# A change to a kernel

A Trainium2 kernel in Tile for eight cores. Each change is traced through the code before it is run; then its result is given, and at the end why.

## The inputs

From the reference program:

~~~python
kernel_name = 'mk_macaron_d1_jaxref_r8_6e2d94'
~~~

The reference program's inputs, by name, type and shape, before any split over the cores:

~~~text
L0_attn_x: bfloat16 [1, 2048, 128]
L0_attn_norm1_w: bfloat16 [128]
L0_attn_norm1_b: bfloat16 [128]
L0_attn_norm2_w: bfloat16 [128]
L0_attn_norm2_b: bfloat16 [128]
L0_attn_wq: bfloat16 [128, 128]
L0_attn_wk: bfloat16 [128, 128]
L0_attn_wv: bfloat16 [128, 128]
L0_attn_wo: bfloat16 [128, 128]
L0_attn_w1: bfloat16 [512, 128]
L0_attn_b1: bfloat16 [512]
L0_attn_w2: bfloat16 [128, 512]
L0_attn_b2: bfloat16 [128]
L0_attn_ls1: bfloat16 [128]
L0_attn_ls2: bfloat16 [128]
L0_ffn_Wr: bfloat16 [128, 8]
L0_ffn_Wu: bfloat16 [7, 128, 512]
L0_ffn_Wg: bfloat16 [7, 128, 512]
L0_ffn_Wd: bfloat16 [7, 512, 128]
L0_ffn_Wu_s: bfloat16 [128, 512]
L0_ffn_Wg_s: bfloat16 [128, 512]
L0_ffn_Wd_s: bfloat16 [512, 128]
~~~

## The kernel

This version passes the check below.

~~~python
import numpy as np
import concourse.bass as bass
import concourse.tile as tile
from concourse import mybir
from concourse.kernels.custom_comms.mesh import tile_mesh_allgather_device
F = mybir.dt.float32
B = mybir.dt.bfloat16
H = mybir.dt.float16
I32 = mybir.dt.int32
ACT = mybir.ActivationFunctionType
OP = mybir.AluOpType
AX = mybir.AxisListType
EPS = 1e-5
WINDOW = 125
CAP = 64
NS = 7 * CAP
RT8 = float(np.sqrt(8.0))
def input_shard_spec():
    return {"L0_attn_x": (None, ("core_a", "core_b", "hbm"), None)}
def _consts():
    import ml_dtypes
    i = np.arange(128)
    ident = np.eye(128)
    ustrict = (i[:, None] < i[None, :]).astype(np.float64)
    rm = np.zeros((128, 128))
    for e in range(128):
        j = e % 8
        if j < 4:
            rm[e + 4, e] = -1.0
        else:
            rm[e - 4, e] = 1.0
    own = ((i[None, :] - i[:, None] >= 0) & (i[None, :] - i[:, None] < WINDOW)).astype(np.float64)
    prev = ((i[None, :] + 128 - i[:, None]) < WINDOW).astype(np.float64)
    hd = i // 8
    before = (hd // 4) * 4 + (hd % 4 + 3) % 4
    bdrot = (hd[:, None] == before[None, :]).astype(np.float64)
    c1 = np.concatenate([ident, ustrict], 1).astype(ml_dtypes.bfloat16)
    qm = ((i[:, None] % 32) // 8 == np.arange(4)[None, :]).astype(np.float64)
    even = (qm[:, 0] + qm[:, 2])[:, None]
    c0, n0 = 75.0 * RT8 / 8.0, -1.02 / 8.0
    odd = 1.0 - even
    cf = np.concatenate([i[:, None], qm, even, odd, c0 * even, c0 * odd, n0 * even, n0 * odd, 0 * even + 1e-12], 1).astype(np.float32)
    c2 = np.concatenate([rm, own, prev, bdrot, bdrot * odd.T * n0 * n0, bdrot * even.T * n0 * n0], 1).astype(ml_dtypes.bfloat16)
    inv = 1.0 / 10000.0 ** (np.arange(0, 8, 2) / 8.0)
    tab = np.zeros((8, 128, 642), np.float64)
    tabh = np.zeros((8, 128, 256), np.float64)
    for c in range(8):
        t = np.arange(256) + c * 256
        f = t[None, :] * inv[i % 4][:, None]
        fh = (t[None, 0:128] - 128) * inv[i % 4][:, None]
        tabh[c] = np.concatenate([np.cos(fh), np.sin(fh)], 1)
        tab[c, :, 0:256] = np.cos(f)
        tab[c, :, 256:512] = np.sin(f)
        tab[c, :, 512:640] = prev * (1.0 if c > 0 else 0.0)
        tab[c, :, 640:642] = 1.0 if c > 0 else 0.0
    return c1, c2, cf, tab.astype(np.float16), tabh.astype(np.float16)
class K:
    pass
def rsqrt(k, out, v, eps):
    k.nc.vector.tensor_scalar(out, v, eps, None, OP.add)
    k.nc.gpsimd.tensor_tensor(out, out, k.mhalf[:, 0:out.shape[1]], OP.pow)
def early_stats(k, src):
    nc = k.nc
    nc.vector.bn_stats(k.st[:, 1, :], src)
    nc.vector.bn_aggr(k.mv[:, 1, :], k.st[:, 1, :])
    rsqrt(k, k.r[:, 1:2], k.mv[:, 1, 1:2], EPS)
class Warm:
    def __init__(self, k):
        self.k, self.t = k, k.pp.tile([128, 512], F, name="warm", tag="a")
    def __call__(self, n):
        for _ in range(n):
            self.k.nc.tensor.matmul(self.t[:, 0:128], lhsT=self.k.ones[:], rhs=self.k.ones[:], start=True, stop=True)
class Acc:
    def __init__(self, nc):
        self.nc, self.start = nc, True
    def __call__(self, out, lhsT, rhs, stop=False):
        self.nc.tensor.matmul(out, lhsT=lhsT, rhs=rhs, start=self.start, stop=stop, skip_group_check=True)
        self.start = False
def moe(k, src, last, hooks, warm):
    nc, tc, wp, pp, dp = k.nc, k.tc, k.wp, k.pp, k.dp
    sfx = "_m2" if last else "_m1"
    def hook(n):
        if n in hooks:
            hooks[n]()
    st, mv, r = k.st, k.mv, k.r
    z = dp.tile([128, 2, 128], B, name="z" + sfx)
    m = dp.tile([128, 2], F, name="m" + sfx)
    mb = m[:].unsqueeze(2).broadcast_to([128, 2, 8])
    oh = dp.tile([128, 2, 8], B, name="oh" + sfx)
    def stats(b):
        nc.vector.bn_stats(st[:, b, :], src[:, b, :])
        nc.vector.bn_aggr(mv[:, b, :], st[:, b, :])
    def onehot():
        nc.vector.reduce_max(m[:], L[:], axis=AX.X)
        nc.vector.tensor_tensor(oh[:], L[:], mb, OP.is_ge)
    def zn(b):
        nc.vector.tensor_scalar(z[:, b, :], k.x2p[b] if last else src[:, b, :], mv[:, b, 0:1], r[:, b:b + 1], OP.subtract, OP.mult)
    def zt(b):
        nc.tensor.transpose(zp[:, b * 128:(b + 1) * 128], z[:, b, :], k.ident)
    zp = pp.tile([128, 256], B, name="zp", tag="b")
    R = pp.tile([128, 2, 8], F, name="R", tag="b")
    nc.tensor.matmul(R[:], lhsT=k.ones[0:1, :], rhs=k.base[0:1, 0:2, :], start=True, stop=False)
    if last:
        L = k.L
        onehot()
        zn(1)
        nc.vector.bn_stats(st[:, 0, :], k.x2p[0])
        nc.scalar.copy(src[:, 0, :], k.x2p[0])
    else:
        tp = pp.tile([128, 256], B, name="tpb", tag="b")
        xT = dp.tile([128, 256], B, name="xTb")
        for b in range(2):
            nc.tensor.transpose(tp[:, b * 128:(b + 1) * 128], src[:, b, :], k.ident)
        warm(4)
        stats(0)
        stats(1)
        rsqrt(k, r[:], mv[:, :, 1], EPS)
        hook("router")
        nc.vector.tensor_copy(xT[:], tp[:])
        L = pp.tile([128, 2, 8], F, name="L", tag="b")
        for b in range(2):
            nc.tensor.matmul(L[:, b, :], lhsT=xT[:, b * 128:(b + 1) * 128], rhs=k.Wr_hi[:], start=True, stop=False)
            nc.tensor.matmul(L[:, b, :], lhsT=xT[:, b * 128:(b + 1) * 128], rhs=k.Wr_lo[:], start=False, stop=True)
        warm(3)
        onehot()
    nc.tensor.matmul(R[:], lhsT=k.ustrict, rhs=oh[:], start=False, stop=False)
    nc.tensor.matmul(R[:, 1, :], lhsT=k.ones[:], rhs=oh[:, 0, :], start=False, stop=True)
    acc = pp.tile([128, 2, 128], F, name="acc", tag="b")
    add = Acc(nc)
    tok = (lambda b: slice(b, None, 2)) if last else (lambda b: slice(b * 128, (b + 1) * 128))
    def srcadd(b):
        if last:
            for q in range(2):
                add.start = b == 0
                add(acc[64 * q:64 * q + 64, b, :], k.ident_f[:, b::2], src[:, q, :])
        else:
            add(acc[:, b, :], k.ident, src[:, b, :])
    if last:
        zt(1)
    warm(8 if last else 3)
    srcadd(0)
    srcadd(1)
    sl = dp.tile([128, 2, 8], F, name="sl" + sfx)
    slot = dp.tile([128, 2], F, name="slot" + sfx)
    ta = dp.tile([128, 2, 8], F, name="ta" + sfx)
    tb = dp.tile([128, 2, 8], F, name="tb" + sfx)
    P = dp.tile([128, 2, NS], B, name="P" + sfx)
    slot_h = dp.tile([128, 2], H, name="sloth" + sfx)
    zT = dp.tile([128, 256], B, name="zT" + sfx)
    srow = pp.tile([128, 256], F, name="srow", tag="b")
    xg = [pp.tile([128, w], F, name="xg", tag="b") for w in (4 * CAP, 3 * CAP)]
    xs = dp.tile([128, NS], B, name="xs" + sfx)
    def pm(lo, hi):
        for b in range(2):
            nc.vector.tensor_scalar(P[:, b, lo:hi], k.iota_h[:, lo:hi], slot[:, b:b + 1], None, OP.is_equal)
    def gather(i):
        lo, hi = ((0, 4 * CAP), (4 * CAP, NS))[i]
        for b in range(2):
            nc.tensor.matmul(xg[i][:], lhsT=z[:, b, :], rhs=P[:, b, lo:hi], start=(b == 0), stop=(b == 1))
    if last:
        nc.vector.tensor_tensor(sl[:], oh[:], R[:], OP.mult)
        nc.vector.bn_aggr(mv[:, 0, :], st[:, 0, :])
        nc.vector.tensor_reduce(slot[:], sl[:], axis=AX.X, op=OP.add)
        rsqrt(k, r[:, 0:1], mv[:, 0, 1:2], EPS)
        nc.vector.tensor_tensor(ta[:], mb, L[:], OP.subtract)
        warm(1)
        pm(0, 4 * CAP)
        zn(0)
        zt(0)
    else:
        zn(0)
        zt(0)
        nc.vector.tensor_tensor(sl[:], oh[:], R[:], OP.mult)
        zn(1)
        zt(1)
        warm(4)
        nc.vector.tensor_reduce(slot[:], sl[:], axis=AX.X, op=OP.add)
        nc.vector.tensor_tensor(ta[:], mb, L[:], OP.subtract)
        pm(0, 4 * CAP)
    nc.scalar.copy(zT[:], zp[:])
    gather(0)
    pm(4 * CAP, NS)
    gather(1)
    nc.vector.tensor_copy(slot_h[:], slot[:])
    nc.gpsimd.tensor_tensor(ta[:], ta[:], r[:].unsqueeze(2).broadcast_to([128, 2, 8]), OP.mult)
    nc.scalar.copy(xs[:, 0:4 * CAP], xg[0][:])
    nc.scalar.activation(tb[:], ta[:], ACT.Tanh, scale=0.5)
    nc.vector.tensor_copy(xs[:, 4 * CAP:], xg[1][:])
    hs = dp.tile([128, 4, 256], B, name="hs" + sfx)
    tiles = {}
    def shA(cc):
        ag, au = tiles["s", cc] = [pp.tile([128, 512], F, name="a", tag="a") for _ in range(2)]
        for a, W in ((ag, k.Wg_s), (au, k.Wu_s)):
            for c in range(2):
                nc.tensor.matmul(a[:, c * 256:(c + 1) * 256], lhsT=W[:, 2 * cc + c::4], rhs=zT[:], start=True, stop=True)
    def shS(cc):
        ag, au = tiles["s", cc]
        s = dp.tile([128, 512], B, name="s" + sfx, tag="s", bufs=3)
        nc.scalar.activation(s[:], ag[:], ACT.Silu)
        nc.vector.scalar_tensor_tensor(hs[:, 2 * cc:2 * cc + 2, :].rearrange("p c t -> p (c t)"), s[:], 0.5, au[:], OP.mult, OP.mult)
    shA(0)
    nc.gpsimd.tensor_scalar(ta[:], tb[:], 1.0, None, OP.add)
    nc.gpsimd.tensor_scalar(tb[:], tb[:], -1.0, 1.0, OP.mult, OP.add)
    nc.vector.reciprocal(ta[:], ta[:])
    nc.gpsimd.tensor_tensor(ta[:], ta[:], tb[:], OP.mult)
    shS(0)
    shA(1)
    for b in range(2):
        nc.tensor.matmul(srow[:, b * 128:(b + 1) * 128], lhsT=slot_h[:, b:b + 1].broadcast_to([128, 128]), rhs=k.ident, start=True, stop=True)
    p = dp.tile([128, 2], F, name="p" + sfx)
    nc.vector.tensor_reduce(p[:], ta[:], axis=AX.X, op=OP.add)
    ph = dp.tile([128, 2], H, name="ph" + sfx)
    shS(1)
    with nc.allow_low_precision(reason="weight of a bf16 operand"):
        nc.vector.reciprocal(ph[:], p[:])
    srow_h = dp.tile([128, 256], H, name="srowh" + sfx)
    nc.scalar.copy(srow_h[:], srow[:])
    PT = dp.tile([128, 4, 256], B, name="PT" + sfx)
    y = dp.tile([128, 4, 128], B, name="y" + sfx)
    ps = dp.tile([128, 4], F, name="psl" + sfx)
    pq = pp.tile([128, 4], F, name="pq", tag="b")
    yps = [pp.tile([128, 2, 128], F, name="yp", tag="b") for _ in range(2)]
    hts = {}
    NE = (2, 2, 2, 1)
    if last:
        k.oh2 = oh
    else:
        k.oh1 = oh
    def eA(g):
        ag, au = tiles["e", g] = [pp.tile([128, 512], F, name="a", tag="a") for _ in range(2)]
        for a, W in ((ag, k.Wg), (au, k.Wu)):
            for i in range(NE[g]):
                e = 2 * g + i
                for c in range(4):
                    o = (i * 4 + c) * CAP
                    nc.tensor.matmul(a[:, o:o + CAP], lhsT=W[:, e, c::4], rhs=xs[:, e * CAP:(e + 1) * CAP], start=True, stop=True)
    def eS(g):
        (ag, au), w = tiles["e", g], NE[g] * CAP
        s = dp.tile([128, 512], B, name="s" + sfx, tag="s", bufs=3)
        nc.scalar.activation(s[:, 0:4 * w], ag[:, 0:4 * w], ACT.Silu)
        h = hts[g] = dp.tile([128, 512], B, name="h" + sfx, tag="h", bufs=3)
        nc.vector.tensor_tensor(h[:, 0:4 * w], s[:, 0:4 * w], au[:, 0:4 * w], OP.mult)
    def eD(g):
        for i in range(NE[g]):
            for c in range(4):
                o = (i * 4 + c) * CAP
                nc.tensor.matmul(yps[g % 2][i * CAP:(i + 1) * CAP, g // 2, :], lhsT=hts[g][:, o:o + CAP], rhs=k.Wd[:, 2 * g + i, c, :], start=(c == 0), stop=(c == 3))
    def eY(g):
        w = NE[g] * CAP
        if not last and g > 1:
            nc.vector.tensor_scalar(y[0:w, g, :], yps[g % 2][0:w, g // 2, :], ps[0:w, g:g + 1], None, OP.mult)
            return
        nc.scalar.activation(y[0:w, g, :], yps[g % 2][0:w, g // 2, :], ACT.Copy, scale=ps[0:w, g:g + 1])
    def eC(g):
        w = NE[g] * CAP
        for b in range(2):
            add(acc[:, b, :], PT[0:w, g, tok(b)], y[0:w, g, :], stop=(g == 3))
    def ePT(g):
        w = NE[g] * CAP
        eng = nc.vector if g == 3 or g == 0 and not last else nc.gpsimd
        eng.tensor_scalar(PT[0:w, g, :], srow_h[0:w, :], float(g * 128), k.iota_p[0:w, 0:1], OP.subtract, OP.is_equal)
    def shD(cs):
        for b in range(2):
            for c in cs:
                add(acc[:, b, :], hs[:, c, tok(b)], k.Wd_s[:, c, :])
    eA(0)
    hook("prep")
    shD((0, 1))
    eA(1)
    for gg in range(4):
        for b in range(2):
            ww = min(128, NS - 128 * gg)
            nc.tensor.matmul(pq[0:ww, gg:gg + 1], lhsT=P[:, b, gg * 128:gg * 128 + ww], rhs=ph[:, b:b + 1], start=(b == 0), stop=(b == 1))
    eS(0)
    ePT(0)
    ePT(1)
    ePT(2)
    eS(1)
    nc.scalar.copy(ps[:, 0:3], pq[:, 0:3])
    nc.scalar.copy(ps[0:64, 3:4], pq[0:64, 3:4])
    eA(2)
    eD(0)
    if last:
        flags_a(k)
    eS(2)
    eY(0)
    eA(3)
    eD(1)
    shD((2, 3))
    eS(3)
    ePT(3)
    if last:
        flags_b(k)
    eY(1)
    if not last:
        nc.scalar.preload_act_table_set("natural_log_exp_and_others")
    eD(2)
    eY(2)
    eD(3)
    eY(3)
    eC(0)
    eC(1)
    eC(2)
    eC(3)
    return acc
def flags_a(k):
    nc = k.nc
    cnt = k.cnt = k.pp.tile([128, 48], F, name="cnt", tag="b")
    nc.tensor.matmul(cnt[:], lhsT=k.ones[0:1, :], rhs=k.lim[:], start=True, stop=False)
    for i, oh in enumerate((k.oh1, k.oh2)):
        for b in range(2):
            nc.tensor.matmul(cnt[:, 8 * i:8 * i + 8], lhsT=k.ones[:], rhs=oh[:, b, :], start=False, stop=False)
    nc.tensor.matmul(cnt[:, 16:48], lhsT=k.ones[:], rhs=k.bad, start=False, stop=True)
def flags_b(k):
    nc, dp = k.nc, k.dp
    fl = dp.tile([128, 2], F, name="fl")
    flb = dp.tile([128, 2], B, name="flb")
    junk = dp.tile([128, 2, 48], F, name="fljunk")
    nc.scalar.activation(junk[:, 0, 0:16], k.cnt[:, 0:16], ACT.Identity, accum_out=fl[:, 0:1])
    nc.scalar.activation(junk[:, 1, :], k.cnt[:], ACT.Relu, accum_out=fl[:, 1:2])
    nc.gpsimd.tensor_scalar(flb[:], fl[:, 0:1].broadcast_to([128, 2]), float(512 - 2 * (7 * CAP + 4096)), fl[:, 1:2], OP.subtract, OP.max)
    tile_mesh_allgather_device(k.tc, k.flx[:], flb[:], "R p f -> S p R f", replica_groups=[list(range(8))])
def attention(k, x1, hooks):
    nc, tc, wp, pp, dp = k.nc, k.tc, k.wp, k.pp, k.dp
    warm = Warm(k)
    st = dp.tile([128, 2, 6], F, name="sta")
    mv = dp.tile([128, 2, 2], F, name="mva")
    for b in range(2):
        nc.vector.bn_stats(st[:, b, :], x1[:, b, :])
    for b in range(2):
        nc.vector.bn_aggr(mv[:, b, :], st[:, b, :])
    r1 = dp.tile([128, 2], F, name="r1")
    r12 = dp.tile([128, 2], F, name="r12")
    zr = dp.tile([128, 2, 2, 128], B, name="zr")
    xc = dp.tile([128, 2, 128], F, name="xc")
    zh = dp.tile([128, 2, 128], B, name="zh")
    hT = dp.tile([128, 256], B, name="hT")
    x1s = dp.tile([128, 2, 128], F, name="x1s")
    zhp = pp.tile([128, 256], B, name="zhp", tag="b")
    hooks["weights"]()
    nc.scalar.activation(r12[:], mv[:, :, 1], ACT.Ln, bias=k.epsc[:, 0:1])
    nc.scalar.activation(r12[:], r12[:], ACT.Exp, scale=-0.5)
    hooks["weight_v"]()
    hooks["ffn_w1"]()
    nc.scalar.activation(r1[:], mv[:, :, 1], ACT.Ln, bias=k.epsc[:, 1:2])
    nc.scalar.activation(r1[:], r1[:], ACT.Exp, scale=-0.5)
    warm(4)
    for b in range(2):
        nc.vector.tensor_scalar(xc[:, b, :], x1[:, b, :], mv[:, b, 0:1], None, OP.subtract)
    for b in range(2):
        nc.vector.tensor_scalar(zh[:, b, :], xc[:, b, :], r12[:, b:b + 1], None, OP.mult)
        nc.tensor.transpose(zhp[:, b * 128:(b + 1) * 128], zh[:, b, :], k.ident)
    warm(6)
    nc.vector.tensor_scalar(hT[:], zhp[:], k.vec[:, 0:1], k.vec[:, 1:2], OP.mult, OP.add)
    nc.vector.tensor_copy(x1s[:], x1[:])
    for b in range(2):
        nc.scalar.activation(zr[:, b, 0, :], xc[:, b, :], ACT.Copy, scale=r1[:, b:b + 1])
    for b in range(2):
        nc.vector.scalar_tensor_tensor(zr[:, b, 1, :], xc[:, b, :], r1[:, b:b + 1], zr[:, b, 0, :], OP.mult, OP.subtract)
    raw, rot = (pp.tile([128, 2, 256], F, name=n, tag="b") for n in ("raw", "rot"))
    for i, t in ((0, raw), (1, rot)):
        for j, w in enumerate((k.wkT, k.wqT)):
            nc.tensor.matmul(t[:, j, :], lhsT=w[:, i * 128:i * 128 + 128], rhs=hT[:], start=True, stop=True)
    vp = pp.tile([128, 2, 128], F, name="vp", tag="b")
    for b in range(2):
        nc.tensor.matmul(vp[:, b, :], lhsT=hT[:, b * 128:(b + 1) * 128], rhs=k.wvT[:], start=True, stop=True)
    hx = k.hx
    raws = dp.tile([128, 2, 256], B, name="raws")
    sq = dp.tile([128, 2, 256], B, name="sq")
    tr, ts = (dp.tile([128, 2, 256], B, name=n) for n in ("tr", "ts"))
    kqr = dp.tile([128, 2, 256], B, name="kqr")
    kr, qr = kqr[:, 0, :], kqr[:, 1, :]
    kmx = dp.tile([128, 2], F, name="kmx")
    kq = dp.tile([128, 2], F, name="kq")
    def csb(i):
        return k.tab[:, i * 256:i * 256 + 256].unsqueeze(1).broadcast_to([128, 2, 256])
    nc.scalar.activation(sq[:, 0, :], raw[:, 0, :], ACT.Square)
    nc.scalar.copy(raws[:], raw[:])
    nc.scalar.activation(sq[:, 1, :], raw[:, 1, :], ACT.Square)
    kn, qn2 = (pp.tile([128, 2, 128], F, name=n, tag="a")[:] for n in ("kn", "qn2"))
    qn = pp.tile([128, 1, 128], F, name="qn", tag="b")
    warm(6)
    nc.tensor.matmul(kn, lhsT=k.bdrot, rhs=sq[:, 0, :], start=True, stop=True)
    for q in range(2):
        nc.tensor.matmul(qn2[:, q, :], lhsT=k.bdhalf[:, q * 128:q * 128 + 128], rhs=sq[:, 1, 128:256], start=True, stop=True)
    nc.tensor.matmul(qn[:, 0, :], lhsT=k.bdrot, rhs=sq[:, 1, 0:128], start=True, stop=True)
    hooks["router2"][0]()
    hooks["ffn_w2"][0]()
    warm(6)
    nc.vector.tensor_tensor(ts[:], rot[:], csb(1), OP.mult)
    nc.vector.tensor_tensor(tr[:], raws[:], csb(0), OP.mult)
    nc.vector.reduce_max(kmx[:], kn, axis=AX.X)
    nc.vector.tensor_tensor(kq[:, 1:2], kmx[:, 0:1], kmx[:, 1:2], OP.max)
    nc.gpsimd.tensor_copy(k.hflag[:], k.tab[:, 640:641])
    nc.gpsimd.tensor_scalar(k.qmaskh[:], k.qmask, k.hflag[:, 0:1], None, OP.mult)
    nc.vector.tensor_tensor(kqr[:], tr[:], ts[:], OP.add)
    km = dp.tile([128, 4, 3, 128], B, name="km")
    va = dp.tile([128, 3, 16, 9], B, name="va")
    nc.gpsimd.memset(va[:, :, :, 8:9], 1.0)
    qm = dp.tile([128, 2, 2, 128], B, name="qm")
    ebd = dp.tile([128, 2, 128], F, name="ebd")
    eb = dp.tile([128, 2, 128], B, name="eb")
    bnd = dp.tile([128, 1, 128], F, name="bnd")
    def shift_a(qb):
        nc.scalar.activation(ebd[:], qn2, ACT.Ln, scale=kq[:, qb:qb + 1], bias=k.tiny[:, 0:1])
        nc.scalar.activation(eb[:], ebd[:], ACT.Exp, scale=0.5)
    def shift_b(qb, q, eng):
        eng.tensor_scalar(qm[:, qb, q, :], qr[:, qb * 128:qb * 128 + 128], (k.meven, k.modd)[q], (k.codd, k.ceven)[q], OP.mult, OP.add)
    def shift_c(qb):
        for q, mk in ((0, k.nodd), (1, k.neven)):
            nc.vector.scalar_tensor_tensor(qm[:, qb, q, :], bnd[:, qb, :], mk, qm[:, qb, q, :], OP.mult, OP.add)
    kr2 = kr.rearrange("p (b t) -> p b t", b=2)
    def qmk(j):
        j = j % 4
        return k.qmask[:, j:j + 1]
    shift_b(1, 0, nc.gpsimd)
    shift_b(1, 1, nc.gpsimd)
    shift_a(1)
    nc.scalar.activation(km[:, 3, 1:3, :], kr2, ACT.Identity, bias=qmk(0), scale=qmk(3))
    nc.scalar.copy(hx[:, 128:256], vp[:, 1, :])
    for j in range(3):
        nc.vector.tensor_scalar(km[:, j, 1:3, :], kr2, qmk(j), qmk(j + 1), OP.mult, OP.add)
    nc.vector.tensor_tensor(qm[:, 1], qm[:, 1], eb[:], OP.subtract)
    nc.gpsimd.tensor_copy(hx[:, 256:257], kmx[:, 1:2])
    nc.gpsimd.tensor_copy(hx[:, 0:128], kr[:, 128:256])
    nc.vector.tensor_copy(va[:, 1:3, :, 0:8], vp[:].rearrange("p b (h d) -> p b h d", d=8))
    hooks["router2"][1]()
    hooks["ffn_w2"][1]()
    with tc.collective(replica_groups=[list(range(8))], shared_outs=[k.every[:]], sems=1) as cc:
        (recv,) = cc.sems
        cc.remote_dma_broadcast_einops(k.every[:], hx[:], remote_sem=recv, repeat="R p f -> S p R f")
        for q in range(2):
            shift_b(0, q, nc.gpsimd)
        cc.wait_inc(recv, 16, acquire=[k.every[:]])
    halo = lambda a, b: k.every[:, bass.ds(k.hslot, 1), a:b].rearrange("p a f -> p (a f)")
    nc.gpsimd.tensor_scalar(kq[:, 0:1], halo(256, 257), k.hflag[:, 0:1], kmx[:, 0:1], OP.mult, OP.max)
    for j in range(4):
        nc.gpsimd.tensor_scalar(km[:, j, 0, :], halo(0, 128), k.qmaskh[:, j:j + 1], qmk(j + 1), OP.mult, OP.add)
    nc.gpsimd.tensor_copy(va[:, 0, :, 0:8], halo(128, 256).rearrange("p (h d) -> p h d", d=8))
    xb = dp.tile([128, 2, 128], F, name="xb")
    h2T = dp.tile([128, 2, 128], B, name="h2T")
    chunks = [(qb, kb, g) for qb, kb in ((1, 1), (1, 2), (0, 1), (0, 0)) for g in range(4)]
    sc, Pt, ops, opa = {}, {}, {}, {}
    def cS(c):
        for i in range(2):
            sc[c + i] = pp.tile([128, 512], F, name="s", tag="a")
        for j in range(4):
            for i in range(2):
                qb, kb, g = chunks[c + i]
                nc.tensor.matmul(sc[c + i][:, j * 128:(j + 1) * 128], lhsT=km[32 * g:32 * g + 32, j, kb, :],
                                 rhs=qm[32 * g:32 * g + 32, qb, j % 2, :], start=True, stop=True)
    def cE(c):
        P = Pt[c] = dp.tile([128, 4, 128], B, name="Pa", tag="Pa", bufs=8)
        nc.scalar.activation(P[:].rearrange("p h q -> p (h q)"), sc[c][:], ACT.Exp, scale=1.0 / RT8)
    def cM(c):
        qb, kb, g = chunks[c]
        mask = k.own if kb == qb + 1 else (k.tab[:, 512:640] if qb == 0 else k.prev)
        nc.vector.tensor_tensor(Pt[c][:], Pt[c][:], mask.unsqueeze(1).broadcast_to([128, 4, 128]), OP.mult)
    def cV(c):
        qb, kb, g = chunks[c]
        if qb not in ops:
            ops[qb] = pp.tile([128, 16, 9], F, name="op", tag="b")
            opa[qb] = Acc(nc)
        for h in range(4):
            opa[qb](ops[qb][:, g * 4 + h, :], Pt[c][:, h, :], va[:, kb, g * 4 + h, :], stop=(c % 8 >= 4))
    rd = dp.tile([128, 2, 16], F, name="rd")
    bad = dp.tile([128, 2, 16], B, name="bad")
    k.bad = bad[:].rearrange("p a b -> p (a b)")
    o = dp.tile([128, 2, 128], B, name="o")
    oT = dp.tile([128, 2, 128], B, name="oT")
    st2 = dp.tile([128, 2, 6], F, name="st2")
    mv2 = dp.tile([128, 2, 2], F, name="mv2")
    rb = dp.tile([128, 2], F, name="rb")
    zb = dp.tile([128, 2, 128], B, name="zb")
    fps, fos = {}, {}
    xbT = dp.tile([128, 2, 128], F, name="xbT")
    def t1(qb):
        op = ops[qb]
        nc.vector.reciprocal(rd[:, qb, :], op[:, :, 8])
        nc.gpsimd.tensor_scalar(bad[:, qb, :], rd[:, qb, :], 1e30, None, OP.is_gt)
        nc.vector.tensor_tensor(o[:, qb, :].rearrange("p (h d) -> p h d", d=8), op[:, :, 0:8], rd[:, qb, :].unsqueeze(2).broadcast_to([128, 16, 8]), OP.mult)
    aos = {}
    def t2a(qb):
        ao = aos[qb] = pp.tile([128, 128], F, name="ao", tag="b")
        for i in range(2):
            nc.tensor.matmul(ao[:], lhsT=k.ident, rhs=zr[:, qb, i, :], start=(i == 0), stop=False)
    def t2p(qb):
        oTp = pp.tile([128, 128], B, name="oTp", tag="b")
        nc.tensor.transpose(oTp[:], o[:, qb, :], k.ident)
        return oTp
    def t2(qb, oTp):
        nc.vector.tensor_copy(oT[:, qb, :], oTp[:])
        nc.tensor.matmul(aos[qb][:], lhsT=oT[:, qb, :], rhs=k.woT[:], start=False, stop=True)
    def t3(qb):
        ao = aos[qb]
        nc.vector.bn_stats(st2[:, qb, :], ao[:])
        nc.vector.bn_aggr(mv2[:, qb, :], st2[:, qb, :])
        rsqrt(k, rb[:, qb:qb + 1], mv2[:, qb, 1:2], EPS)
    def t3x(qb):
        nc.vector.tensor_tensor(xb[:, qb, :], x1s[:, qb, :], aos[qb][:], OP.add)
    def t4(qb):
        nc.vector.tensor_scalar(zb[:, qb, :], aos[qb][:], mv2[:, qb, 0:1], rb[:, qb:qb + 1], OP.subtract, OP.mult)
    def t4p(qb):
        zbp = pp.tile([128, 128], B, name="zbp", tag="b")
        nc.tensor.transpose(zbp[:], zb[:, qb, :], k.ident)
        return zbp
    def t4b(qb):
        fp = fps[qb] = pp.tile([128, 4, 128], F, name="fp", tag="a")
        fadd = fps[qb, 0] = Acc(nc)
        for c in range(4):
            fadd(fp[:, c, :], k.b1row[:, c::4], k.ones[:])
    def t5(qb, zbp):
        nc.vector.tensor_scalar(h2T[:, qb, :], zbp[:], k.vec[:, 2:3], k.vec[:, 3:4], OP.mult, OP.add)
    def t5b(qb):
        for c in range(4):
            fps[qb, 0](fps[qb][:, c, :], k.w1T[:, c, :], h2T[:, qb, :], stop=True)
    def t6a(qb):
        xbp = pp.tile([128, 128], F, name="xbp", tag="b")
        nc.tensor.transpose(xbp[:], xb[:, qb, :], k.ident_f[:])
        return xbp
    def t6b(qb, xbp):
        nc.vector.tensor_copy(xbT[:, qb, :], xbp[:])
    def t6(qb):
        t6b(qb, t6a(qb))
    cS(0)
    cS(2)
    def step(c):
        if c == 4:
            t2a(1)
            t2a(0)
        elif c == 9:
            t1(1)
            for b in (1, 0):
                nc.gpsimd.tensor_tensor(x1s[:, b, :], x1s[:, b, :], k.b2bc[:], OP.add)
        elif c == 11:
            st_["oTp"] = t2p(1)
        elif c == 12:
            t2(1, st_["oTp"])
    st_ = {}
    for c in range(16):
        cE(c)
        if c == 4:
            nc.scalar.activation(bnd[:, 0, :], qn[:, 0, :], ACT.Ln, scale=kq[:, 0:1], bias=k.tiny[:, 0:1])
            nc.scalar.activation(bnd[:, 0, :], bnd[:, 0, :], ACT.Exp, scale=0.5)
        if c == 15:
            nc.scalar.preload_act_table(ACT.Gelu)
        cM(c)
        if c == 4:
            shift_c(0)
        if c == 11:
            cS(14)
        if c > 1:
            cV(c - 2)
        if c % 2 == 1 and c < 11:
            cS(c + 3)
        step(c)
    cV(14)
    cV(15)
    t3(1)
    t1(0)
    oTp = t2p(0)
    t4b(1)
    t3x(1)
    t2(0, oTp)
    t4(1)
    zbp = t4p(1)
    xbp = t6a(1)
    t3(0)
    t5(1, zbp)
    x2 = dp.tile([128, 2, 128], F, name="x2")
    k.L = pp.tile([128, 2, 8], F, name="L2", tag="b")
    def f0a(qb):
        fo = fos[qb] = pp.tile([128, 128], F, name="fo", tag="a")
        nc.tensor.matmul(fo[:], lhsT=k.ident_f[:], rhs=xb[:, qb, :], start=True, stop=False)
    def f0b(qb):
        nc.tensor.matmul(k.L[:, qb, :], lhsT=xbT[:, qb, :], rhs=k.Wr_c[:], start=True, stop=False)
    def f1L(qb):
        for c in range(4):
            nc.tensor.matmul(k.L[:, qb, :], lhsT=fT[:, qb, c, :], rhs=k.w2r[:, c, :], start=False, stop=(c == 3))
    def f1F(qb):
        if qb:
            fos[qb] = pp.tile([128, 128], F, name="fo", tag="a")
        for c in range(4):
            nc.tensor.matmul(fos[qb][:], lhsT=fT[:, qb, c, :], rhs=k.w2T[:, c, :], start=(qb == 1 and c == 0), stop=(c == 3))
    fT = dp.tile([128, 2, 4, 128], B, name="fT")
    t4b(0)
    warm = Warm(k)
    t5b(1)
    warm(3)
    nc.scalar.activation(fT[:, 1], fps[1][:], ACT.Gelu)
    t3x(0)
    t6b(1, xbp)
    t4(0)
    zbp = t4p(0)
    warm(3)
    f1F(1)
    t5(0, zbp)
    t5b(0)
    f0a(0)
    xbp = t6a(0)
    nc.scalar.activation(fT[:, 0], fps[0][:], ACT.Gelu)
    nc.scalar.preload_act_table(ACT.Silu)
    nc.vector.tensor_tensor(x2[:, 1, :], fos[1][:], xb[:, 1, :], OP.add)
    t6b(0, xbp)
    f0b(1)
    f1L(1)
    f0b(0)
    warm = Warm(k)
    warm(6)
    k.x2p = [fos[0][:], x2[:, 1, :]]
    k.pre()
    f1L(0)
    f1F(0)
    return x2, warm
def dense_moe(k, src, nb, dst):
    nc, pp, dp = k.nc, k.pp, k.dp
    def tile(shape, dt, name):
        return dp.tile(shape, dt, name="dm_" + name, tag="dm_" + name, bufs=1)
    for b in range(nb):
        x = src[:, b, :]
        st, mv, r = tile([128, 6], F, "st"), tile([128, 2], F, "mv"), tile([128, 1], F, "r")
        nc.vector.bn_stats(st[:], x)
        nc.vector.bn_aggr(mv[:], st[:])
        rsqrt(k, r[:], mv[:, 1:2], EPS)
        tp = pp.tile([128, 128], F, name="dm_tp", tag="b")
        nc.tensor.transpose(tp[:], x, k.ident_f[:])
        xT = tile([128, 128], F, "xT")
        nc.vector.tensor_copy(xT[:], tp[:])
        L = pp.tile([128, 8], F, name="dm_L", tag="b")
        nc.tensor.matmul(L[:], lhsT=xT[:], rhs=k.Wr_c[:], start=True, stop=True)
        m, oh, ta, tb, p = tile([128, 1], F, "m"), tile([128, 8], F, "oh"), tile([128, 8], F, "ta"), tile([128, 8], F, "tb"), tile([128, 1], F, "p")
        nc.vector.reduce_max(m[:], L[:], axis=AX.X)
        nc.vector.tensor_tensor(oh[:], L[:], m[:].broadcast_to([128, 8]), OP.is_ge)
        nc.vector.tensor_tensor(oh[:], oh[:], k.first[:], OP.mult)
        nc.vector.reduce_max(p[:], oh[:], axis=AX.X)
        nc.vector.tensor_tensor(oh[:], k.first[:], p[:].broadcast_to([128, 8]), OP.is_equal)
        nc.vector.tensor_tensor(ta[:], m[:].broadcast_to([128, 8]), L[:], OP.subtract)
        nc.vector.tensor_scalar(ta[:], ta[:], r[:, 0:1], None, OP.mult)
        nc.scalar.activation(tb[:], ta[:], ACT.Tanh, scale=0.5)
        nc.vector.tensor_scalar(ta[:], tb[:], 1.0, None, OP.add)
        nc.vector.reciprocal(ta[:], ta[:])
        nc.vector.tensor_scalar(tb[:], tb[:], -1.0, 1.0, OP.mult, OP.add)
        nc.vector.tensor_tensor(ta[:], ta[:], tb[:], OP.mult)
        nc.vector.tensor_reduce(p[:], ta[:], axis=AX.X, op=OP.add)
        nc.vector.reciprocal(p[:], p[:])
        nc.vector.tensor_scalar(oh[:], oh[:], p[:, 0:1], None, OP.mult)
        z = tile([128, 128], B, "z")
        nc.vector.tensor_scalar(z[:], x, mv[:, 0:1], r[:, 0:1], OP.subtract, OP.mult)
        zp = pp.tile([128, 128], B, name="dm_zp", tag="b")
        nc.tensor.transpose(zp[:], z[:], k.ident)
        zT = tile([128, 128], B, "zT")
        nc.vector.tensor_copy(zT[:], zp[:])
        nc.vector.tensor_copy(dst[:, b, :], x)
        for e in range(8):
            up, gp = (pp.tile([128, 512], F, name="dm_a", tag="a") for _ in range(2))
            for t, W in ((gp, k.Wg_s[:] if e == 7 else k.Wg[:, e, :]), (up, k.Wu_s[:] if e == 7 else k.Wu[:, e, :])):
                for c in range(4):
                    nc.tensor.matmul(t[:, c * 128:(c + 1) * 128], lhsT=W[:, c::4], rhs=zT[:], start=True, stop=True)
            s, h = tile([128, 512], B, "s"), tile([128, 512], B, "h")
            nc.scalar.activation(s[:], gp[:], ACT.Silu)
            nc.vector.tensor_tensor(h[:], s[:], up[:], OP.mult)
            yp = pp.tile([128, 128], F, name="dm_y", tag="b")
            for c in range(4):
                nc.tensor.matmul(yp[:], lhsT=h[:, c * 128:(c + 1) * 128], rhs=k.Wd_s[:, c, :] if e == 7 else k.Wd[:, e, c, :], start=(c == 0), stop=(c == 3))
            nc.vector.scalar_tensor_tensor(dst[:, b, :], yp[:], 0.5 if e == 7 else oh[:, e:e + 1], dst[:, b, :], OP.mult, OP.add)
def slow_path(k, xt, xo):
    nc, pp, dp = k.nc, k.pp, k.dp
    def tile(shape, dt, name, bufs=1):
        return dp.tile(shape, dt, name="sl_" + name, tag="sl_" + name, bufs=bufs)
    xf = tile([128, 3, 128], F, "xf")
    x1 = tile([128, 3, 128], F, "x1")
    tile_mesh_allgather_device(k.tc, k.every_x[:], xt[:, 1, :], "R p f -> S p R f", replica_groups=[list(range(8))])
    nc.gpsimd.tensor_copy(xf[:, 0, :], k.every_x[:, bass.ds(k.hslot, 1), :].rearrange("p a f -> p (a f)"))
    nc.vector.tensor_copy(xf[:, 1:3, :], xt[:])
    dense_moe(k, xf, 3, x1)
    st, mv, r1, r12 = tile([128, 3, 6], F, "st"), tile([128, 3, 2], F, "mv"), tile([128, 3], F, "r1"), tile([128, 3], F, "r12")
    hp = pp.tile([128, 384], B, name="sl_hp", tag="b")
    zh, hT = tile([128, 128], B, "zh", 2), tile([128, 384], B, "hT")
    for b in range(3):
        nc.vector.bn_stats(st[:, b, :], x1[:, b, :])
        nc.vector.bn_aggr(mv[:, b, :], st[:, b, :])
        rsqrt(k, r12[:, b:b + 1], mv[:, b, 1:2], EPS * EPS / (1.0 + EPS))
        rsqrt(k, r1[:, b:b + 1], mv[:, b, 1:2], EPS)
        nc.vector.tensor_scalar(zh[:], x1[:, b, :], mv[:, b, 0:1], r12[:, b:b + 1], OP.subtract, OP.mult)
        nc.tensor.transpose(hp[:, b * 128:(b + 1) * 128], zh[:], k.ident)
    nc.vector.tensor_scalar(hT[:], hp[:], k.vec[:, 0:1], k.vec[:, 1:2], OP.mult, OP.add)
    rope = tile([128, 2, 384], B, "rope")
    t0, t1 = tile([128, 384], F, "t0"), tile([128, 384], F, "t1")
    for q, w in ((0, k.wkT), (1, k.wqT)):
        for i, t in ((0, t0), (1, t1)):
            ps = pp.tile([128, 384], F, name="sl_p", tag="b")
            nc.tensor.matmul(ps[:], lhsT=w[:, i * 128:i * 128 + 128], rhs=hT[:], start=True, stop=True)
            nc.vector.tensor_tensor(t[:, 0:128], ps[:, 0:128], k.tabh[:, i * 128:i * 128 + 128], OP.mult)
            nc.vector.tensor_tensor(t[:, 128:384], ps[:, 128:384], k.tab[:, i * 256:i * 256 + 256], OP.mult)
        nc.vector.tensor_tensor(rope[:, q, :], t0[:], t1[:], OP.add)
    vp = pp.tile([128, 3, 128], F, name="sl_v", tag="b")
    for b in range(3):
        nc.tensor.matmul(vp[:, b, :], lhsT=hT[:, b * 128:(b + 1) * 128], rhs=k.wvT[:], start=True, stop=True)
    v = tile([128, 3, 128], B, "v")
    nc.vector.tensor_copy(v[:], vp[:])
    qj = tile([128, 4, 256], B, "qj")
    for j in range(4):
        nc.vector.tensor_scalar(qj[:, j, :], rope[:, 1, 128:384], k.qmask[:, j:j + 1], None, OP.mult)
    add = tile([128, 2, 256], F, "add")
    pm = tile([128, 128], B, "pm")
    nc.vector.tensor_copy(pm[:], k.tab[:, 512:640])
    for qb in range(2):
        mp = pp.tile([128, 256], B, name="sl_m", tag="b")
        nc.tensor.transpose(mp[:, 0:128], pm[:] if qb == 0 else k.prev, k.ident)
        nc.tensor.transpose(mp[:, 128:256], k.own, k.ident)
        nc.vector.tensor_scalar(add[:, qb, :], mp[:], -1.0, 1e30, OP.add, OP.mult)
    x2 = tile([128, 2, 128], F, "x2")
    for qb in range(2):
        o = tile([128, 128], B, "o")
        for h in range(16):
            g, j = h // 4, h % 4
            s = pp.tile([128, 256], F, name="sl_s", tag="a")
            nc.tensor.matmul(s[:], lhsT=qj[32 * g:32 * g + 32, j, qb * 128:qb * 128 + 128], rhs=rope[32 * g:32 * g + 32, 0, qb * 128:qb * 128 + 256], start=True, stop=True)
            sm, mx, den, P = tile([128, 256], F, "sm"), tile([128, 1], F, "mx"), tile([128, 1], F, "den"), tile([128, 256], B, "P")
            nc.vector.tensor_tensor(sm[:], s[:], add[:, qb, :], OP.add)
            nc.vector.reduce_max(mx[:], sm[:], axis=AX.X)
            nc.vector.tensor_scalar(mx[:], mx[:], -1.0 / RT8, None, OP.mult)
            nc.scalar.activation(P[:], sm[:], ACT.Exp, scale=1.0 / RT8, bias=mx[:, 0:1], accum_out=den[:, 0:1])
            nc.vector.reciprocal(den[:], den[:])
            tp = pp.tile([128, 256], B, name="sl_t", tag="b")
            PT = tile([128, 256], B, "PT")
            for i in range(2):
                nc.tensor.transpose(tp[:, i * 128:i * 128 + 128], P[:, i * 128:i * 128 + 128], k.ident)
            nc.vector.tensor_copy(PT[:], tp[:])
            op = pp.tile([128, 8], F, name="sl_o", tag="b")
            for i in range(2):
                nc.tensor.matmul(op[:], lhsT=PT[:, i * 128:i * 128 + 128], rhs=v[:, qb + i, h * 8:h * 8 + 8], start=(i == 0), stop=(i == 1))
            nc.vector.tensor_scalar(o[:, h * 8:h * 8 + 8], op[:], den[:, 0:1], None, OP.mult)
        tp = pp.tile([128, 128], B, name="sl_t2", tag="b")
        nc.tensor.transpose(tp[:], o[:], k.ident)
        oT = tile([128, 128], B, "oT")
        nc.vector.tensor_copy(oT[:], tp[:])
        ao = pp.tile([128, 128], F, name="sl_ao", tag="b")
        nc.tensor.matmul(ao[:], lhsT=oT[:], rhs=k.woT[:], start=True, stop=True)
        b1, zb, h2 = tile([128, 128], F, "b1"), tile([128, 128], B, "zb"), tile([128, 128], B, "h2")
        st2, mv2, rb = tile([128, 6], F, "st2"), tile([128, 2], F, "mv2"), tile([128, 1], F, "rb")
        nc.vector.tensor_scalar(b1[:], x1[:, qb + 1, :], mv[:, qb + 1, 0:1], r1[:, qb + 1:qb + 2], OP.subtract, OP.mult)
        nc.vector.tensor_tensor(b1[:], b1[:], ao[:], OP.add)
        nc.vector.bn_stats(st2[:], b1[:])
        nc.vector.bn_aggr(mv2[:], st2[:])
        rsqrt(k, rb[:], mv2[:, 1:2], EPS)
        nc.vector.tensor_scalar(zb[:], b1[:], mv2[:, 0:1], rb[:, 0:1], OP.subtract, OP.mult)
        nc.tensor.transpose(tp[:], zb[:], k.ident)
        nc.vector.tensor_scalar(h2[:], tp[:], k.vec[:, 2:3], k.vec[:, 3:4], OP.mult, OP.add)
        fp = pp.tile([128, 4, 128], F, name="sl_fp", tag="b")
        fT = tile([128, 4, 128], B, "fT")
        for c in range(4):
            nc.tensor.matmul(fp[:, c, :], lhsT=k.w1T[:, c, :], rhs=h2[:], start=True, stop=False)
            nc.tensor.matmul(fp[:, c, :], lhsT=k.b1row[0:1, c::4], rhs=k.ones[0:1, :], start=False, stop=True)
        nc.scalar.activation(fT[:], fp[:], ACT.Gelu)
        fo = pp.tile([128, 128], F, name="sl_fo", tag="b")
        for c in range(4):
            nc.tensor.matmul(fo[:], lhsT=fT[:, c, :], rhs=k.w2T[:, c, :], start=(c == 0), stop=False)
        nc.tensor.matmul(fo[:], lhsT=k.ones[0:1, :], rhs=k.b2s[0:1, :], start=False, stop=True)
        nc.vector.tensor_tensor(b1[:], b1[:], x1[:, qb + 1, :], OP.add)
        nc.vector.tensor_tensor(x2[:, qb, :], b1[:], fo[:], OP.add)
    x3 = tile([128, 2, 128], F, "x3")
    dense_moe(k, x2, 2, x3)
    for b in range(2):
        for q in range(2):
            yp = pp.tile([64, 128], F, name="sl_y", tag="b")
            nc.tensor.matmul(yp[:], lhsT=k.ident_f[:, b::2], rhs=x3[:, q, :], start=True, stop=True)
            nc.vector.tensor_copy(xo[64 * q:64 * q + 64, b, :], yp[:])
def kernel(tc, ins, outs):
    nc = tc.nc
    out = outs[0]
    k = K()
    k.nc, k.tc = nc, tc
    i_ = {n.replace("L0_attn_", "").replace("L0_ffn_", ""): v[:] for n, v in ins.items()}
    c1, c2, cf, tab, tabh = _consts()
    c1_d = nc.inline_tensor(c1, name="cst_1")
    c2_d = nc.inline_tensor(c2, name="cst_2")
    cf_d = nc.inline_tensor(cf, name="cst_f")
    tab_d = nc.inline_tensor(tab, name="cst_tab")
    tabh_d = nc.inline_tensor(tabh, name="cst_tabh")
    with tc.sbuf_pool(name="w", bufs=1) as wp, tc.sbuf_pool(name="d", bufs=1) as dp, tc.psum_pool(name="ps", bufs=1) as pp0, \
            tc.manual_schedule(engines={nc.tensor.engine, nc.vector.engine, nc.scalar.engine, nc.gpsimd.engine}):
        k.wp, k.dp = wp, dp
        class PP:
            def tile(self, shape, dt, name, tag):
                return pp0.tile(shape, dt, name=name, tag=tag, bufs=4)
        k.pp = pp = PP()
        xt = wp.tile([128, 2, 128], B, name="xt")
        nc.sync.dma_start(out=xt[:], in_=i_["x"][0].rearrange("(b p) d -> p b d", p=128))
        c1t = wp.tile([128, 256], B, name="c1t")
        nc.scalar.dma_start(out=c1t[:], in_=c1_d[:])
        k.ident, k.ustrict = c1t[:, 0:128], c1t[:, 128:256]
        Wr = wp.tile([128, 8], B, name="Wr")
        nc.gpsimd.dma_start(out=Wr[:], in_=i_["Wr"])
        k.Wu_s = wp.tile([128, 512], B, name="Wu_s")
        k.Wg_s = wp.tile([128, 512], B, name="Wg_s")
        k.Wd_s = wp.tile([128, 4, 128], B, name="Wd_s")
        nc.scalar.dma_start(out=k.Wg_s[:], in_=i_["Wg_s"])
        nc.sync.dma_start(out=k.Wu_s[:], in_=i_["Wu_s"])
        nc.scalar.preload_act_table(ACT.Silu)
        cft = wp.tile([128, 12], F, name="cft")
        nc.gpsimd.dma_start(out=cft[:], in_=cf_d[:])
        k.iota_p, k.qmask, k.meven, k.modd = cft[:, 0:1], cft[:, 1:5], cft[:, 5:6], cft[:, 6:7]
        k.ceven, k.codd, k.neven, k.nodd, k.tiny = (cft[:, 7 + j:8 + j] for j in range(5))
        vrow = wp.tile([6, 128], B, name="vrow")
        k.b1row = wp.tile([128, 512], B, name="b1row")
        nc.gpsimd.memset(k.b1row[:], 0.0)
        br = wp.tile([1, 2, 128], B, name="br")
        k.Wu = wp.tile([128, 7, 512], B, name="Wu")
        k.Wg = wp.tile([128, 7, 512], B, name="Wg")
        k.Wd = wp.tile([128, 7, 4, 128], B, name="Wd")
        k.tab = wp.tile([128, 642], H, name="tab")
        c2t = wp.tile([128, 512], B, name="c2t")
        k.rm2, k.own, k.prev, k.bdrot = c2t[:, 0:128], c2t[:, 128:256], c2t[:, 256:384], c2t[:, 384:512]
        wsm = {n: wp.tile([128, 128], B, name=n + "_sb") for n in ("wk", "wq", "wv", "wo")}
        w1s = wp.tile([128, 4, 128], B, name="w1s")
        w2s = wp.tile([128, 512], B, name="w2s")
        def load_up(lo, hi):
            nc.sync.dma_start(out=k.Wg[:, lo:hi, :], in_=i_["Wg"][lo:hi].rearrange("e p f -> p e f"))
            small()
            nc.sync.dma_start(out=k.Wu[:, lo:hi, :], in_=i_["Wu"][lo:hi].rearrange("e p f -> p e f"))
            small()
        def load_down(lo, hi):
            nc.sync.dma_start(out=k.Wd[:, lo:hi, :, :], in_=i_["Wd"][lo:hi].rearrange("e (p c) d -> p e c d", c=4))
            small()
        def load_experts(lo, hi):
            load_up(lo, hi)
            load_down(lo, hi)
        smalls = [(vrow[j:j + 1, :], n) for j, n in enumerate(["norm1_w", "norm1_b", "norm2_w", "norm2_b", "ls1", "ls2"])]
        smalls += [(k.b1row[0:1, :], "b1"), (br[:, 0, :], "b2"), (br[:, 1, :], "ls2")]
        def small():
            if smalls:
                dst, n = smalls.pop(0)
                nc.sync.dma_start(out=dst, in_=i_[n].unsqueeze(0))
        load_experts(0, 2)
        nc.sync.dma_start(out=k.Wd_s[:], in_=i_["Wd_s"].rearrange("(p c) d -> p c d", c=4))
        load_experts(2, 4)
        pid = nc.sync.partition_id()
        load_up(4, 6)
        load_up(6, 7)
        load_down(4, 6)
        load_down(6, 7)
        nc.sync.dma_start(out=c2t[:], in_=c2_d[:, 0:512])
        k.bdhalf = wp.tile([128, 256], B, name="c3t")
        for n in ("wk", "wq", "wv"):
            nc.sync.dma_start(out=wsm[n][:], in_=i_[n])
        nc.sync.dma_start(out=w1s[:], in_=i_["w1"].rearrange("(p c) d -> p c d", c=4))
        nc.sync.dma_start(out=w2s[:], in_=i_["w2"])
        nc.sync.dma_start(out=wsm["wo"][:], in_=i_["wo"])
        nc.sync.dma_start(out=k.tab[:], in_=tab_d[bass.ds(pid, 1), :, :].rearrange("a p f -> (a p) f"))
        k.tabh = wp.tile([128, 256], H, name="tabh")
        nc.sync.dma_start(out=k.tabh[:], in_=tabh_d[bass.ds(pid, 1), :, :].rearrange("a p f -> (a p) f"))
        nc.sync.dma_start(out=k.bdhalf[:], in_=c2_d[:, 512:768])
        gpid = nc.gpsimd.partition_id()
        k.hslot = nc.gpsimd.snap((gpid + 7) % 8)
        k.ones = wp.tile([128, 128], B, name="ones")
        nc.vector.memset(k.ones[:], 1.0)
        k.epsc = wp.tile([128, 2], F, name="epsc")
        nc.vector.memset(k.epsc[:, 0:1], EPS * EPS / (1.0 + EPS))
        nc.vector.memset(k.epsc[:, 1:2], EPS)
        k.first = wp.tile([128, 8], F, name="first")
        for e in range(8):
            nc.vector.memset(k.first[:, e:e + 1], float(8 - e))
        k.mhalf = wp.tile([128, 2], F, name="mhalf")
        nc.vector.memset(k.mhalf[:], -0.5)
        mcol = wp.tile([128, 128], B, name="mcol")
        nc.vector.memset(mcol[:], 1.0 / 128.0)
        k.base = wp.tile([1, 2, 8], B, name="base")
        for e in range(8):
            nc.vector.memset(k.base[:, :, e:e + 1], float(CAP * e) if e < 7 else 16384.0)
        k.iota_h = wp.tile([128, NS], H, name="iota_h")
        nc.gpsimd.iota(k.iota_h[:], pattern=[[1, NS]], base=0, channel_multiplier=0, allow_small_or_imprecise_dtypes=True)
        warm = Warm(k)
        warm(18)
        wm = pp.tile([128, 8], F, name="wm", tag="b")
        nc.tensor.matmul(wm[:], lhsT=mcol[:], rhs=Wr[:], start=True, stop=True)
        k.Wr_c = wp.tile([128, 8], F, name="Wr_c")
        k.Wr_hi = wp.tile([128, 8], B, name="Wr_hi")
        k.Wr_lo = wp.tile([128, 8], B, name="Wr_lo")
        k.ident_f = wp.tile([128, 128], F, name="ident_f")
        k.vec = wp.tile([128, 6], F, name="vec")
        k.wkT = wp.tile([128, 256], B, name="wkT")
        k.wqT = wp.tile([128, 256], B, name="wqT")
        k.wvT = wp.tile([128, 128], B, name="wvT")
        k.woT = wp.tile([128, 128], B, name="woT")
        k.w1T = wp.tile([128, 4, 128], B, name="w1T")
        k.w2T = wp.tile([128, 4, 128], B, name="w2T")
        k.w2r = wp.tile([128, 4, 8], B, name="w2r")
        k.b2s = wp.tile([1, 128], B, name="b2s")
        k.hx = wp.tile([128, 258], B, name="hx")
        k.every = wp.tile([128, 8, 258], B, name="every_h")
        k.qmaskh = wp.tile([128, 4], F, name="qmaskh")
        k.every_x = wp.tile([128, 8, 128], B, name="every_x")
        k.hflag = wp.tile([128, 1], F, name="hflag")
        k.b2bc = wp.tile([128, 128], F, name="b2bc")
        w2x = wp.tile([128, 512], B, name="w2x")
        wos = wp.tile([128, 128], B, name="wos")
        def router():
            nc.vector.tensor_tensor(k.Wr_c[:], Wr[:], wm[:], OP.subtract)
            nc.vector.tensor_copy(k.Wr_hi[:], k.Wr_c[:])
            nc.vector.tensor_tensor(k.Wr_lo[:], k.Wr_c[:], k.Wr_hi[:], OP.subtract)
        def prep():
            vp_ = pp.tile([128, 6], B, name="vecp", tag="b")
            nc.tensor.transpose(vp_[:], vrow[:], k.ident[0:6, 0:6])
            nc.vector.tensor_copy(k.vec[:], vp_[:])
            nc.vector.tensor_scalar(k.vec[:, 0:1], k.vec[:, 0:1], float((1.0 + EPS) ** -0.5), None, OP.mult)
            nc.gpsimd.tensor_copy(k.ident_f[:], k.ident)
            nc.gpsimd.memset(k.hx[:, 256:258], 0.0)
            nc.gpsimd.tensor_tensor(k.b2s[:], br[:, 0, :], br[:, 1, :], OP.mult)
        def weights():
            for n, dst in (("wk", k.wkT), ("wq", k.wqT)):
                t = pp.tile([128, 256], F, name="wtp", tag="a")
                nc.tensor.matmul(t[:, 0:128], lhsT=wsm[n][:], rhs=k.ident, start=True, stop=True)
                nc.tensor.matmul(t[:, 128:256], lhsT=wsm[n][:], rhs=k.rm2, start=True, stop=True)
                nc.scalar.copy(dst[:], t[:])
        def weight_v():
            t = pp.tile([128, 128], B, name="wtp2", tag="a")
            nc.tensor.transpose(t[:], wsm["wv"][:], k.ident)
            nc.scalar.copy(k.wvT[:], t[:])
        def ffn_w1():
            t = pp.tile([128, 4, 128], B, name="wtp3", tag="a")
            for c in range(4):
                nc.tensor.transpose(t[:, c, :], w1s[:, c, :], k.ident)
            nc.scalar.copy(k.w1T[:], t[:])
            nc.gpsimd.tensor_scalar(w2x[:], w2s[:], k.vec[:, 5:6], None, OP.mult)
            nc.gpsimd.tensor_scalar(wos[:], wsm["wo"][:], k.vec[:, 4:5], None, OP.mult)
        tw = {}
        def ffn_w2():
            t = tw["w2"] = pp.tile([128, 5, 128], B, name="wtp4", tag="b")
            for c in range(4):
                nc.tensor.transpose(t[:, c, :], w2x[:, c::4], k.ident)
            nc.tensor.transpose(t[:, 4, :], wos[:], k.ident)
        def ffn_w2b():
            nc.vector.tensor_copy(k.w2T[:], tw["w2"][:, 0:4, :])
            nc.vector.tensor_copy(k.woT[:], tw["w2"][:, 4, :])
        def router2():
            tb_ = pp.tile([128, 160], F, name="w2rp", tag="b")
            t = tw["r"] = tb_[:, 0:32].rearrange("p (c e) -> p c e", c=4)
            tw["b2"] = tb_[:, 32:160]
            for c in range(4):
                nc.tensor.matmul(t[:, c, :], lhsT=w2x[:, c::4], rhs=k.Wr_hi[:], start=True, stop=False)
                nc.tensor.matmul(t[:, c, :], lhsT=w2x[:, c::4], rhs=k.Wr_lo[:], start=False, stop=True)
            nc.tensor.matmul(tw["b2"], lhsT=k.ones[0:1, :], rhs=k.b2s[:], start=True, stop=True)
        def router2b():
            nc.vector.tensor_copy(k.w2r[:], tw["r"])
            nc.vector.tensor_copy(k.b2bc[:], tw["b2"])
        def ln_tiles(sfx):
            k.st = dp.tile([128, 2, 6], F, name="st" + sfx)
            k.mv = dp.tile([128, 2, 2], F, name="mv" + sfx)
            k.r = dp.tile([128, 2], F, name="r" + sfx)
        def pre():
            ln_tiles("_m2")
            early_stats(k, k.x2p[1])
        k.pre = pre
        ln_tiles("_m1")
        k.lim = wp.tile([1, 48], B, name="lim")
        nc.gpsimd.memset(k.lim[:], 0.0)
        nc.gpsimd.memset(k.lim[:, 0:16], float(-CAP))
        nc.gpsimd.memset(k.lim[:, 7:16:8], -4096.0)
        k.flx = wp.tile([128, 8, 2], B, name="flx")
        k.xo = wp.tile([128, 256], B, name="xob")
        x1 = moe(k, xt, False, {"router": router, "prep": prep}, warm)
        x2, warm = attention(k, x1, {"weights": weights, "weight_v": weight_v, "ffn_w1": ffn_w1, "ffn_w2": (ffn_w2, ffn_w2b), "router2": (router2, router2b)})
        acc = moe(k, x2, True, {}, warm)
        fm = wp.tile([1, 1], F, name="fm")
        fi = wp.tile([1, 1], I32, name="fi")
        xo = k.xo
        nc.vector.tensor_copy(xo[:].rearrange("p (b d) -> p b d", b=2), acc[:])
        every = wp.tile([128, 8, 256], B, name="every")
        def exchange():
            dst = out[0].rearrange("(r p b) d -> p r (b d)", p=128, b=2)
            halves = [slice(32 * i, 32 * i + 32) for i in range(4)]
            with tc.collective(replica_groups=[list(range(8))], shared_outs=[every[:]], sems=4) as cc:
                incs = [cc.remote_dma_broadcast_einops(every[h], xo[h], remote_sem=cc.sems[i], repeat="R p f -> S p R f") for i, h in enumerate(halves)]
                for i, h in enumerate(halves):
                    cc.wait_inc(cc.sems[i], incs[i], acquire=[every[h]])
            for h, eng in zip(halves, (nc.sync, nc.scalar, nc.sync, nc.scalar)):
                eng.dma_start(out=dst[h], in_=every[h])
        exchange()
        nc.vector.reduce_max(fm[:], k.flx[0:1], axis=AX.XY)
        nc.vector.tensor_scalar(fi[:], fm[:], 0.5, None, OP.is_gt)
        reg = nc.values_load(fi[0:1, 0:1], min_val=0, max_val=1)
        with tc.If(reg > 0):
            slow_path(k, xt, xo[:].rearrange("p (b d) -> p b d", b=2))
            exchange()
~~~

## The check

Each version is built for the chip and then run in the instruction-level simulator with its race detector on. The run must end, and the outputs must be finite and agree with the reference within bounds. A version can fail by a data race, a semaphore race, a deadlock, NaN or inf, wrong values, a read of memory that it has not written, or a refusal by the build. The simulator fills memory that was never written with NaN and refuses most reads of bytes that still belong to an earlier tile. Tile gives a tile its slot at its first write; tiles of one tag take their slots in the order in which the code first writes them, while other ready work may be reordered; a deadlock over slots is found when the kernel is built.

## Change 1, to the kernel above

~~~diff
--- before.py
+++ after.py
@@ -158,10 +158,10 @@
         for b in range(2):
             nc.tensor.matmul(xg[i][:], lhsT=z[:, b, :], rhs=P[:, b, lo:hi], start=(b == 0), stop=(b == 1))
     if last:
+        nc.vector.bn_aggr(mv[:, 0, :], st[:, 0, :])
+        rsqrt(k, r[:, 0:1], mv[:, 0, 1:2], EPS)
         nc.vector.tensor_tensor(sl[:], oh[:], R[:], OP.mult)
-        nc.vector.bn_aggr(mv[:, 0, :], st[:, 0, :])
         nc.vector.tensor_reduce(slot[:], sl[:], axis=AX.X, op=OP.add)
-        rsqrt(k, r[:, 0:1], mv[:, 0, 1:2], EPS)
         nc.vector.tensor_tensor(ta[:], mb, L[:], OP.subtract)
         warm(1)
         pm(0, 4 * CAP)
@@ -586,7 +586,8 @@
     t4b(0)
     warm = Warm(k)
     t5b(1)
-    warm(3)
+    xbp0 = t6a(0)
+    warm(2)
     nc.scalar.activation(fT[:, 1], fps[1][:], ACT.Gelu)
     t3x(0)
     t6b(1, xbp)
@@ -595,20 +596,19 @@
     warm(3)
     f1F(1)
     t5(0, zbp)
+    t6b(0, xbp0)
     t5b(0)
     f0a(0)
-    xbp = t6a(0)
     nc.scalar.activation(fT[:, 0], fps[0][:], ACT.Gelu)
     nc.scalar.preload_act_table(ACT.Silu)
     nc.vector.tensor_tensor(x2[:, 1, :], fos[1][:], xb[:, 1, :], OP.add)
-    t6b(0, xbp)
+    k.x2p = [fos[0][:], x2[:, 1, :]]
+    k.pre()
     f0b(1)
     f1L(1)
     f0b(0)
     warm = Warm(k)
-    warm(6)
-    k.x2p = [fos[0][:], x2[:, 1, :]]
-    k.pre()
+    warm(3)
     f1L(0)
     f1F(0)
     return x2, warm
~~~

### Trace

1. Hunks, in order.
 - moe, `last` branch: `bn_aggr(mv[:, 0, :], st[:, 0, :])` and `rsqrt(k, r[:, 0:1], ...)` move ahead of the `sl` product (SBUF mv, r; PSUM R).
 - attention tail: `xbp0 = t6a(0)` moves up behind `t5b(1)`, and `warm(3)` becomes `warm(2)` (tag "b" PSUM tile, reads xb[:, 0, :]).
 - `t6b(0, xbp0)` moves up before `t5b(0)` (writes xbT[:, 0, :]).
 - `k.x2p` and `k.pre()` move before `f0b(1)` (st, mv, r of "_m2").
 - `warm(6)` becomes `warm(3)`.

2. moe hunk. Is st[:, 0] written before the moved `bn_aggr`? `nc.vector.bn_stats(st[:, 0, :], k.x2p[0])` stands in the earlier `if last:` block. The tracked RAW dependency orders the pair. `rsqrt` writes r[:, 0:1] through vector and then gpsimd. Its readers, `zn(0)` and the gpsimd product with `r[:]`, come later. The `sl` operands oh and R were complete before the move, and R is the only PSUM tensor input of that instruction. Nothing is lost here.

3. `k.pre()` hunk. It calls `ln_tiles("_m2")` and then `early_stats(k, k.x2p[1])`. The operand is x2[:, 1, :], written one line earlier by `nc.vector.tensor_tensor(x2[:, 1, :], fos[1][:], xb[:, 1, :], OP.add)`. `k.x2p[0]` is only a view of fos[0], whose tile exists since `f0a(0)`; its data is first read in moe, after `f1F(0)`. The new st, mv and r tiles were formerly made a few lines later and have no other user in between. The move is sound.

4. Slots of tag "b", four buffers. First writes run op(1), ao(1), ao(0), op(0), oTp(1), oTp(0), zbp(1), xbp(1), then now xbp0, zbp(0), L2. At xbp0:
 - ao(1) had its last reads in `t3x(1)` and `t4(1)`; zbp(1) was read in `t5(1, zbp)`; both op tiles and both oTp tiles are consumed.
 - Live: ao(0), until `t4(0)`, and xbp(1), until `t6b(1, xbp)`. xbp0 is the third.
 
 zbp(0) is then at most the fourth. L2, first written in `f0b(1)`, follows `t4(0)`, `t6b(1)`, `t5(0)` and `t6b(0)` on vector, so slots are free. No wait points back to a later PE instruction, so no deadlock appears. Tag "a" keeps its first-write order: fp(1), fp(0), warm, fo(1), fo(0), warm.

5. Operands of the moved transpose. `t6a(0)` issues `nc.tensor.transpose(xbp[:], xb[:, qb, :], k.ident_f[:])` with qb = 0. Who writes xb[:, 0, :] before that? The only writer is `t3x`: `nc.vector.tensor_tensor(xb[:, qb, :], x1s[:, qb, :], aos[qb][:], OP.add)`. Calls in code order:
 - `t3x(1)`, after `t4b(1)`, writes xb[:, 1, :] only;
 - `xbp = t6a(1)` reads xb[:, 1, :], which is sound;
 - `t5b(1)`, then `xbp0 = t6a(0)` reads xb[:, 0, :];
 - `warm(2)`, the Gelu, then `t3x(0)` writes xb[:, 0, :].
 
 So the read precedes the only write. Before the change, `xbp = t6a(0)` stood after `t3x(0)`, behind `f0a(0)`.

6. Could dependency tracking repair that order? Dependencies come from the access history in code order, so the pair is recorded as WAR: `t3x(0)` waits for the transpose, never the reverse. The wrong order is thus enforced, and no race is reported for it. The slot of xb exists already through `t3x(1)`, so the build has a tile with an owner.

7. What do the bytes hold? xb is `dp.tile([128, 2, 128], F, name="xb")` in a pool with bufs=1 under its own name, so no earlier tile of its tag left data there. Block 0 occupies the first 512 bytes per partition, block 1 the next 512; `t3x(1)` fills only the second. The simulator's never-written fill is NaN, so the transpose streams unwritten memory.

8. Consequence. `t6b(0, xbp0)` copies it into xbT[:, 0, :], `f0b(0)` multiplies it with k.Wr_c into k.L[:, 0, :], and moe uses those logits for `onehot()` and the gate. `f0a(0)` still reads the proper xb, since it follows `t3x(0)`, so only the router path is spoilt. NaN downstream is the effect; the unwritten read comes first.

9. The reduced `warm` counts write only junk PSUM tiles that nobody reads.

10. Weighing. One fault is certain on every schedule: the transpose in `t6a(0)` reads xb[:, 0, :] before `t3x(0)` writes it. It is met in the simulator, after a build that these lines give no reason to stop. NaN in the logits is the second face of the same fault. The forecast is failure by a read of never-written memory.

Verdict before the run: it reads memory that it has not written, or goes out of bounds (chance of passing: 2 in 100).

### Result

The version produced NaN or inf.

~~~text
concourse.bass_interp.WorkerFailure: Worker process crashed during simulation: 1 (exit code 1), 2 (exit code 1), 3 (exit code 1), 4 (exit code 1), 5 (exit code 1), 6 (exit code 1), 7 (exit code 1), 8 (exit code 1)
Worker 1 raised bass_rust.NonfiniteError: xbp_940 has 16384 nan elements, 100%
(The other workers' errors are in this exception's `raised`, and on stderr.)
~~~

## Trying a fix

Steps 5 and 7 hold: `xbp_940` is the tile of `xbp0 = t6a(0)`, and its 16384 NaN are all 128 × 128 transposed elements of unwritten xb[:, 0, :]. Moving `t3x(0)` ahead supplies them, leaving vector order and the transpose's new place unchanged.

~~~diff
--- before.py
+++ after.py
@@ -587,8 +587,8 @@
     warm = Warm(k)
     t5b(1)
+    t3x(0)
     xbp0 = t6a(0)
     warm(2)
     nc.scalar.activation(fT[:, 1], fps[1][:], ACT.Gelu)
-    t3x(0)
     t6b(1, xbp)
     t4(0)
~~~

`t3x(0)` needs only x1s and ao(0), both complete in earlier code, so the transpose now waits for a finished write. Vector still runs `t5(1, zbp)`, `t3x(0)`, `t6b(1, xbp)`. In tag "b", ao(0), xbp(1), xbp0 and zbp(0) fill exactly four slots, and nothing older stays live. A slot deadlock is the main risk, and the other hunks look sound, so a pass is likely. Chance of passing: 92 in 100.

The patched version passed the check.

The run confirms that `t3x(0)` before `xbp0 = t6a(0)` suffices in the simulator; the patched version was not run on a chip. It cures the fault: the transpose now waits for that write. The forecast's "fill exactly four slots" is false: zbp(0) is first written after `t4(0)`, when ao(0) and xbp(1) are done. By the same rule `xbp0 = t6a(0)` directly behind `t3x(0)`'s old place would also mend it. No run tested the other hunks alone.

## Why change 1 failed

Two rules decide it: the simulator fills never-written memory with NaN, and Tile takes the order of accesses to a tile from the code, so a read placed before its only writer is kept before it. Before the change, `xbp = t6a(0)` stood behind `f0a(0)`, after `t3x(0)`, and the same tracking made it wait.

A chip would be harmed too (not run): the transpose would take whatever bytes stood in xb[:, 0, :], giving wrong routing without any error.

The trace in hindsight. The forecast named the right cause but not the kind of failure that was reported: it expected a read of unwritten memory to be reported, and the run reported NaN. Steps 5 and 6 decided the cause, and they hold; step 10 and the verdict missed the kind of failure. The read went through, and the check stopped at the transpose's own output, before the logits that step 8 follows. The moved `k.pre()` and moe lines stand unchanged in the patched version, which passed with them. Step 4's finding of no deadlock over slots is borne out by the failing version itself, because such a deadlock is found at the build and this version reached the simulator; the patched version keeps the same order of first writes in tag "b" and was built too.

To carry over. When a read such as a transpose is hoisted past other calls, list every writer of the exact slice it reads and check that those before it in code order cover the slice, because Tile turns a read placed before its writer into a write-after-read edge.
